# A change to a kernel

A Trainium2 kernel in raw Bass. Each change is traced through the code before it is run; then its result is given, and at the end why.

## The inputs

From the reference program:

~~~python
kernel_name = 'mk_seq_preln_d2_jaxref_r8_e67c14'
~~~

The reference program's inputs, by name, type and shape:

~~~text
L0_attn_tokens: float32 [8, 256, 128]
L0_attn_Wq: float32 [128, 256]
L0_attn_Wkv: float32 [128, 1280]
L0_attn_Wout: float32 [1024, 128]
L0_ffn_w_gate: int32 [384, 128]
L0_ffn_w_up: int32 [384, 128]
L0_ffn_w_down: int32 [128, 384]
L1_attn_W: float32 [128]
L1_attn_U: float32 [128]
L1_attn_time_mix_k: float32 [1, 1, 128]
L1_attn_time_mix_v: float32 [1, 1, 128]
L1_attn_time_mix_r: float32 [1, 1, 128]
L1_attn_Wk: float32 [128, 128]
L1_attn_Wv: float32 [128, 128]
L1_attn_Wr: float32 [128, 128]
L1_attn_Wo: float32 [128, 128]
L1_ffn_router_w: float32 [128, 8]
L1_ffn_router_b: float32 [8]
L1_ffn_w1: float32 [8, 128, 512]
L1_ffn_b1: float32 [8, 512]
L1_ffn_w2: float32 [8, 512, 128]
L1_ffn_b2: float32 [8, 128]
~~~

## The kernel

This version passes the check below. Parts that the changes do not touch are left out, as marked.

~~~python
from contextlib import ExitStack
import concourse.bass as bass
from concourse import mybir
F32 = mybir.dt.float32
BF16 = mybir.dt.bfloat16
I32 = mybir.dt.int32
U32 = mybir.dt.uint32
ALU = mybir.AluOpType
ACT = mybir.ActivationFunctionType
AX = mybir.AxisListType
P = 128
BATCH, T = 8, 256
TOKENS = BATCH * T
TILES = TOKENS // P
TPB = T // P
LN_EPS = 1e-5
HEADS, DK, DV = 16, 16, 64
# ... lines 18 to 20 left out
class At:
# ... lines 22 to 25 left out
    def count(self, per, k=0):
        n = self.c * per + k
        return max(n, 0) if isinstance(self.i, int) else self.i * (2 * per) + n
# ... lines 29 to 49 left out
def rsqrt(nc, link, y, x, a, yi, xi):
    rsqrt_guess(nc, link, yi, xi)
    for _ in range(3):
# ... lines 53 to 55 left out
def attention_phase(nc, x_in, Wq, Wkv, Wout, ident_in, pick_in, sel_in, halves_in, x_res, sem_of, load_next, prepare_next, ahead, wkv):
    with ExitStack() as ctx:
        def sb(name, shape, dt=F32):
            return ctx.enter_context(nc.sbuf_tensor("at_" + name, shape, dt))
        def bank(name, shape=(P, 512)):
            return ctx.enter_context(nc.psum_tensor("at_" + name, list(shape), F32))
        sem = sem_of("at")
# ... lines 63 to 66 left out
        ident = sb("ident", [P, P])
# ... lines 68 to 88 left out
        OUT, QK, VS = slice(0, 32), slice(32, 96), slice(96, 128)
# ... lines 90 to 100 left out
        xt, g_bank, u_bank, y_bank = (sim[j // 2][:, j % 2, :] for j in range(4))
# ... lines 102 to 123 left out
        LAST = BATCH - 1
        @block.sync
        def _(sp):
            sp.dma_start(xr[:, 0:Q4, :], x_tiles[:, 0:Q4, :]).then_inc(x_loaded[0], 16)
            sp.dma_start(ident[:, :], ident_in).then_inc(ident_loaded, 16)
            for s, src in enumerate((Wq.rearrange("p (h d) -> p h d", h=HEADS), kv_view[:, :, 0:DK])):
                for g in range(GROUPS_QK):
                    for p in range(2):
                        at = 8 * g + 4 * p
                        sp.dma_start(w_qk[:, s, g, :].rearrange("p (h e d) -> p h e d", e=2, d=DK)[:, :, p, :],
                                     src[:, at:at + 4, :]).then_inc(w_qk_loaded, 16)
# ... lines 135 to 139 left out
        def _(pe):
            mm = nc.tensor.matmul
            def transpose_x(b, bank):
                pe.wait_ge(xn_ready, b + 1)
                for t in range(TPB):
                    last = nc.tensor.transpose(bank[:, t * P:(t + 1) * P], xn[:, t, :], ident[:, :])
                last.then_inc(tx_done, 1)
            def project_qk(b, s, bank):
                pe.wait_ge(xT_ready, b + 1)
                for g in range(GROUPS_QK):
                    last = mm(bank[:, g * T:(g + 1) * T], w_qk[:, s, g, :], xnT[b % 2][:, :], start=True, stop=True)
                last.then_inc(qk_done, 1)
            def project_v(b, j, bank):
                t, half = j // 2, j % 2
                mm(bank[:, :], xnT[b % 2][:, t * P:(t + 1) * P], w_v[:, half * 512:(half + 1) * 512],
                   start=True, stop=True).then_inc(v_done, 1)
            def norms(out_of, qk_of, bank):
                turns = ()
                if out_of is not None:
                    pe.wait_ge(osq_ready, QUADS * (out_of + 1))
                    turns += (0, 1)
                if qk_of is not None:
                    pe.wait_ge(qk_ready, 2 * qk_of + 2)
                    turns += (2,)
                for u in turns:
                    for g in range(4):
                        x = sq_qk[:, g, :] if u == 2 else osq[out_of % 2][:, 2 * g + u, :]
                        last = mm(bank[32 * g:32 * (g + 1), 0:T], pick[:, u, :], x, start=u == turns[0], stop=u == turns[-1])
                last.then_inc(ns_done, 1)
            def transpose_norms(n, bank):
                pe.wait_ge(ns_copied, n)
                for t in range(TPB):
                    last = nc.tensor.transpose(bank[:, T + t * P:T + (t + 1) * P], squares[:, t * P:(t + 1) * P], ident[:, :])
                last.then_inc(nst_done, 1)
            def scores(Q):
# ... lines 175 to 177 left out
                for j in range(TPB):
                    for h in range(4):
                        if Q and j == 0 and h % 2 == 0:
                            pe.wait_ge(attn_ready, 2 * Q - 1 + h // 2)
                        at = slice(32 * h, 32 * (h + 1))
                        last = mm(sim[h // 2][:, h % 2, j * T:(j + 1) * T], k[b % 2][n % 2][at, n // 2, j * P:(j + 1) * P],
                                  q[b % 2][at, n // 2, :], start=True, stop=True)
                        if j and h % 2:
                            last.then_inc(sim_done, 1)
            def values(Q):
# ... lines 188 to 192 left out
                for half in range(2):
                    pe.wait_ge(attn_ready, 2 * Q + half + 1)
                    for j in range(TPB):
                        for e in range(2):
                            h = 4 * n + 2 * half + e
                            last = mm(av[e * DV:(e + 1) * DV, half * T:(half + 1) * T], v_raw[b % 2][:, j, h * DV:(h + 1) * DV],
# ... lines 199 to 205 left out
            def spread(b, j, bank):
                pe.wait_ge(fT_ready, b + 1)
                for e in range(2):
                    last = mm(bank[:, e * T:(e + 1) * T], sel[:, 2 * j + e, :], fT[:, :], start=True, stop=True)
                last.then_inc(bc_done, 1)
            def output(b, bank):
                pe.wait_ge(on_ready, 4 * b + 4)
                for t in range(TPB):
                    for s in range(PAIRS):
                        last = mm(bank[:, t * P:(t + 1) * P], ob[b % 3][:, s, t * P:(t + 1) * P], w_out[:, s, :],
                                  start=s == 0, stop=s == PAIRS - 1)
                last.then_inc(out_done, 1)
            def attend(Q, between=None):
                if Q + 1 < QUADS * BATCH:
                    scores(Q + 1)
                if between is not None:
                    between()
                values(Q)
            def slot(b):
                nxt, far, old = b + 1 <= LAST, b + 2 <= LAST, b > 1
# ... lines 226 to 297 left out
            o, last = LAST - 1, LAST
# ... lines 299 to 305 left out
            ahead.up(pe, 0, 0, u_bank)
# ... lines 307 to 312 left out
            ahead.up(pe, 0, 1, u_bank)
# ... lines 314 to 316 left out
            ahead.up(pe, 0, 2, u_bank)
# ... lines 318 to 321 left out
            ahead.up(pe, 1, 0, u_bank)
# ... lines 323 to 326 left out
            ahead.up(pe, 1, 1, u_bank)
# ... lines 328 to 330 left out
            ahead.up(pe, 1, 2, u_bank)
# ... lines 332 to 344 left out
        def _(act):
# ... lines 346 to 404 left out
            def slot(b):
                nxt, far = b + 1 <= LAST, b + 2 <= LAST
# ... lines 407 to 440 left out
            for b in range(BATCH):
                if b == LAST - 1:
# ... lines 443 to 448 left out
            copy_fT(LAST - 1, m2)
# ... lines 450 to 456 left out
            tanh(LAST)
            ahead.normalize_f(act, 2)
            ahead.silu_of(act, 1, 1, g_bank)
            copy_fT(LAST, m2)
            ahead.copy_f(act, 2, xt)
            ahead.silu_of(act, 1, 2, g_bank)
            ahead.normalize_w(act, 0)
# ... lines 464 to 468 left out
        def _(dve):
            v = nc.vector
            link = Chain(dve, dve_chain)
            def normalize_x(b):
                if b:
                    dve.wait_ge(tx_done, b)
                for t in range(TPB):
                    at = TPB * b + t
                    last = v.tensor_scalar(xn[:, t, :], xr[:, at, :], mv[:, at, 0:1], rstd[:, at:at + 1], ALU.subtract, ALU.mult)
                last.then_inc(xn_ready, 1)
            def read_norms(n, out_of, qk_of, bank):
# ... lines 480 to 485 left out
                if out_of is not None:
                    last = v.tensor_tensor(z[:, OUT].rearrange("p (t g c) -> p t g c", t=TPB, g=4), sums_in[:, :, :, 0:4],
                                           r4[out_of % 3][:, :, :].rearrange("p t (g c) -> p t g c", g=4), ALU.mult)
                if qk_of is not None:
                    last = v.tensor_copy(z[:, QK].rearrange("p (t g c) -> p t g c", t=TPB, g=4), sums_in[:, :, :, 4:12])
                last.then_inc(ns_read, 1)
            def reduce_v(b, t):
# ... lines 493 to 495 left out
                at = VS.start + t * HEADS
                v.reduce_sum(z[:, at:at + HEADS], sq_v[:, t, :].rearrange("p (h d) -> p h d", d=DV), AX.X).then_inc(vsum_ready, 1)
            def scale_v(b, half):
# ... lines 499 to 502 left out
                v.tensor_tensor(heads, heads, key_factor[b % 2][:, :, own].unsqueeze(3).to_broadcast([P, TPB, HEADS // 2, DV]),
# ... lines 504 to 514 left out
            def residual(b, bank):
                dve.wait_ge(out_done, b + 1)
                at = x_res[:, b * T:(b + 1) * T]
                v.tensor_tensor(at, at, bank[:, 0:T], ALU.add).then_inc(x1_ready, 1)
# ... lines 519 to 521 left out
            def slot(b):
                nxt, far, old = b + 1 <= LAST, b + 2 <= LAST, b > 1
# ... lines 524 to 533 left out
                if b == LAST:
# ... lines 535 to 547 left out
                if b == LAST:
                    ahead.inverse_deviations(link, ahead.of_ffn, 0, 2 * TPC, ahead.ln_f_ready)
# ... lines 550 to 552 left out
                if b == LAST - 1:
# ... lines 554 to 582 left out
            o, last = LAST - 1, LAST
            scale_ob(o, 0, of_last[0])
            scale_ob(o, 1, of_last[1])
            ahead.hidden(dve, 0, 0, u_bank)
# ... lines 587 to 589 left out
            ahead.hidden(dve, 0, 1, u_bank)
            read_norms(BATCH + 2, last, None, m1)
            ahead.inverse_deviations(link, ahead.of_ffn, 2 * TPC, 3 * TPC, ahead.ln_f_ready)
            ahead.hidden(dve, 0, 2, u_bank)
# ... lines 594 to 598 left out
            ahead.hidden(dve, 1, 0, u_bank)
            ahead.inverse_deviations(link, ahead.of_mix, 0, TPC, ahead.ln_ready)
            ahead.hidden(dve, 1, 1, u_bank)
            scale_ob(last, 0, of_end[0])
            scale_ob(last, 1, of_end[1])
            ahead.hidden(dve, 1, 2, u_bank)
# ... lines 605 to 610 left out
            ahead.inverse_deviations(link, ahead.of_mix, 2 * TPC, 3 * TPC, ahead.ln_ready)
            residual(last, m1)
        @block.gpsimd
        def _(pool):
# ... lines 615 to 620 left out
            g.tensor_copy(ident16[:, :], ident[:, :]).then_inc(consts_ready, 1)
# ... lines 622 to 630 left out
            def inverse_norms(n, out_of, qk_of):
                pool.wait_ge(ns_read, n)
                if qk_of is not None:
                    pool.wait_ge(vsum_ready, 2 * qk_of + 2)
                at = slice(0 if out_of is not None else QK.start, VS.stop if qk_of is not None else OUT.stop)
                x, y, a = zx[:, at], zy[:, at], za[:, at]
                link(g.tensor_scalar(x, z[:, at], NORM_FLOOR, None, ALU.max))
                link(g.tensor_scalar(y.bitcast(I32), x.bitcast(I32), -0.5, RSQRT_MAGIC, ALU.mult, ALU.add))
                for _ in range(3):
# ... lines 640 to 643 left out
                if qk_of is not None:
# ... lines 645 to 650 left out
                if out_of is not None:
# ... lines 652 to 667 left out
            def slot(b):
                nxt = b + 1 <= LAST
# ... lines 670 to 677 left out
            for b in range(BATCH):
                if b == LAST - 1:
                    prepare_next(pool, nc.gpsimd)
                slot(b)
            inverse_norms(BATCH + 2, LAST, None)
            factors(LAST)
CHUNKS = 4
TPC = TILES // CHUNKS
CW = TPC * P
# ... lines 687 to 689 left out
class FfnInputs:
    def __init__(self, ctx, nc):
# ... lines 692 to 694 left out
        self.ident = ctx.enter_context(nc.sbuf_tensor("ff_ident", [P, P], F32))
        self.loaded, self.w_ready = (ctx.enter_context(nc.semaphore(n)) for n in ("ff_loaded", "ff_w_ready"))
    def load(self, sp, w_gate_t, w_up_t, w_down_t, ident_in):
# ... lines 698 to 701 left out
        sp.dma_start(self.ident[:, :], ident_in).then_inc(self.loaded, 16)
# ... lines 703 to 709 left out
class WkvInputs:
    def __init__(self, ctx, nc):
        def sb(name, shape):
            return ctx.enter_context(nc.sbuf_tensor("wk_" + name, shape, F32))
        self.w = {m: sb("w_" + m, [P, P]) for m in ("k", "v", "r", "o")}
        self.w_old = {m: sb("w_old_" + m, [P, P]) for m in MIX}
        self.ident, self.minus = sb("ident", [P, P]), sb("minus", [P, P])
        self.cols, self.keep = sb("cols", [P, 5]), sb("keep", [P, 3])
        self.minus_u = sb("minus_u", [P, 1])
        self.loaded, self.prepared = (
            ctx.enter_context(nc.semaphore("wk_" + n)) for n in ("loaded", "prepared"))
    def load(self, sp, W, U, mixes, weights_t, ident_in):
# ... lines 722 to 725 left out
        sp.dma_start(self.ident[:, :], ident_in).then_inc(self.loaded, 16)
    def prepare(self, pool, g):
        pool.wait_ge(self.loaded, 160)
        g.tensor_scalar(self.keep[:, :], self.cols[:, 2:5], -1.0, 1.0, ALU.mult, ALU.add).then_inc(self.prepared, 1)
        g.tensor_scalar(self.minus[:, :], self.ident[:, :], -1.0, None, ALU.mult).then_inc(self.prepared, 1)
# ... lines 731 to 737 left out
EXPERTS, EXPERT_HIDDEN, CAPACITY = 8, 512, 320
SLOTS = EXPERTS * CAPACITY
# ... lines 740 to 743 left out
ROW = P + 2 * EXPERTS
FAR = 1e6
def moe_consts(np):
    tokens = np.arange(TILES, dtype=np.float32) * P + np.arange(P, dtype=np.float32)[:, None]
    return {
        "iota": np.tile(np.arange(EXPERTS, dtype=np.float32), (P, 1)),
        "tri": np.triu(np.ones((P, P), np.float32)),
        "tokens": tokens,
    }
class MoeInputs:
    def __init__(self, ctx, nc):
        def sb(name, shape):
            return ctx.enter_context(nc.sbuf_tensor("mo_" + name, shape, F32))
        self.ident, self.tri32 = sb("ident", [P, P]), sb("tri32", [P, P])
        self.iota, self.tokens = sb("iota", [P, EXPERTS]), sb("tokens", [P, TILES])
        self.rw, self.rb = sb("rw", [P, EXPERTS]), sb("rb", [P, EXPERTS])
        self.b1_rows, self.b2 = sb("b1_rows", [EXPERTS * KB, P]), sb("b2", [P, EXPERTS * P])
# ... lines 761 to 765 left out
        self.blank_ready, self.emptied, self.zeroed = (
            ctx.enter_context(nc.semaphore("mo_" + n)) for n in ("blank_ready", "emptied", "zeroed"))
        self.consts_loaded, *self.w1_loaded = (ctx.enter_context(nc.semaphore(n)) for n in ("mo_consts", "mo_w1_0", "mo_w1_1"))
        self.w2_loaded = [ctx.enter_context(nc.semaphore(f"mo_w2_{i}")) for i in range(2)]
    def load(self, sp, a):
        for dst, src in ((self.ident[:, :], a["c_ident"]), (self.rw[:, :], a["router_w"]), (self.tri32[:, :], a["tri"]),
# ... lines 772 to 779 left out
    def make_blanks(self, g):
        g.memset(self.empty[:, :, 0:P + EXPERTS], 0.0).then_inc(self.blank_ready, 1)
        g.memset(self.empty[:, :, P + EXPERTS:ROW], FAR).then_inc(self.blank_ready, 1)
# ... lines 783 to 790 left out
    def load_w1(self, sp, a, e):
        sp.dma_start(self.w1[e.par][:, :], a["w1"][bass.ds(e.count(1), 1), :, :].rearrange("e p h -> (e p) h")).then_inc(
            self.w1_loaded[e.par], 16)
    def load_w2(self, sp, a, e):
        sp.dma_start(self.w2[e.par][:, :, :], a["w2"][bass.ds(e.count(1), 1), :, :].rearrange(
            "e (k p) d -> p (e k) d", p=P)).then_inc(self.w2_loaded[e.par], 16)
def normal_tiles(sb, n):
    return {"stats": sb("stats", [P, n, 6]), "mv": sb("mv", [P, n, 2]), "var": sb("var", [P, n]),
            "rstd": sb("rstd", [P, n]), "a": sb("a", [P, n]), "shift": sb("shift", [P, n])}
class Ahead:
    def __init__(self, ctx, nc, ffn, x_res):
        def sb(name, shape):
            return ctx.enter_context(nc.sbuf_tensor("ah_" + name, shape, F32))
        def sem(name):
            return ctx.enter_context(nc.semaphore("ah_" + name))
        self.nc, self.ffn, self.x_res = nc, ffn, x_res
        self.xf, self.xfT = sb("xf", [P, TPC, P]), [sb(f"xfT{i}", [P, CW]) for i in range(2)]
# ... lines 808 to 825 left out
    def transpose(self, src, xt, done):
        for a in range(TPC):
            last = self.nc.tensor.transpose(xt[:, a * P:(a + 1) * P], src(a), self.ffn.ident[:, :])
# ... lines 829 to 835 left out
    def gate(self, pe, c, k, bank):
# ... lines 837 to 839 left out
        self.nc.tensor.matmul(bank, self.ffn.w_gu[:, 0, k * P:(k + 1) * P], self.xfT[c % 2][:, :], start=True,
                              stop=True).then_inc(self.gate_done, 1)
    def up(self, pe, c, k, bank):
        pe.wait_ge(self.xfT_ready, c + 1)
        if HB * c + k:
            pe.wait_ge(self.h_ready, HB * c + k)
        self.nc.tensor.matmul(bank, self.ffn.w_gu[:, 1, k * P:(k + 1) * P], self.xfT[c % 2][:, :], start=True,
                              stop=True).then_inc(self.up_done, 1)
# ... lines 848 to 856 left out
    def normalize(self, dst, c, t, at, done):
        for a in range(TPC):
            n = c * TPC + a
            last = self.nc.scalar.activation(dst(a), self.x_res[:, n * P:(n + 1) * P], ACT.Identity,
                                             bias=t["shift"][:, at + a:at + a + 1], scale=t["rstd"][:, at + a:at + a + 1])
# ... lines 862 to 867 left out
    def normalize_w(self, act, c):
        act.wait_ge(self.ln_ready, c + 1)
        if c:
            act.wait_ge(self.tw_done, c)
        self.normalize(lambda a: self.xw[:, a, :], c, self.of_mix, 2 * c * TPC, self.xw_ready)
    def copy_f(self, act, c, xt):
# ... lines 874 to 876 left out
        self.nc.scalar.copy(self.xfT[c % 2][:, :], xt).then_inc(self.xfT_ready, 1)
# ... lines 878 to 887 left out
    def hidden(self, dve, c, k, bank):
        dve.wait_ge(self.silu_ready, HB * c + k + 1)
        dve.wait_ge(self.up_done, HB * c + k + 1)
        if c:
            dve.wait_ge(self.down_done, c)
        self.nc.vector.tensor_tensor(self.h[:, k, :], self.silu[k][:, :], bank, ALU.mult).then_inc(self.h_ready, 1)
# ... lines 894 to 899 left out
    def statistics(self, link, t, at, c):
        for a in range(TPC):
            n = c * TPC + a
            link.done(self.nc.vector.bn_stats(t["stats"][:, at + a, :], self.x_res[:, n * P:(n + 1) * P]))
# ... lines 904 to 910 left out
    def inverse_deviations(self, link, t, first, end, done):
        nc = self.nc
        var, rstd, a = (t[n][:, first:end] for n in ("var", "rstd", "a"))
        link.wait()
        link(nc.vector.tensor_scalar(var, t["mv"][:, first:end, 1], LN_EPS, None, ALU.add))
        rsqrt(nc, link, rstd, var, a, rstd.bitcast(I32), var.bitcast(I32))
        self.shifts(t, first, end, done)
    def shifts(self, t, first, end, done):
        self.nc.vector.scalar_tensor_tensor(t["shift"][:, first:end], t["mv"][:, first:end, 0], -1.0, t["rstd"][:, first:end],
                                            ALU.mult, ALU.mult).then_inc(done, 1)
class RouteState:
    def __init__(self, ctx, nc):
        def sb(name, shape, dt=F32):
            return ctx.enter_context(nc.sbuf_tensor("ro_" + name, shape, dt))
# ... lines 925 to 927 left out
def mid_phase(nc, ahead, wkv, moe, state, x_res, sem_of, load_next):
    with ExitStack() as ctx:
        def sb(name, shape, dt=F32):
            return ctx.enter_context(nc.sbuf_tensor("mi_" + name, shape, dt))
        def bank(name):
            return ctx.enter_context(nc.psum_tensor("mi_" + name, [P, 512], F32))
        sem = sem_of("mi")
        NB = CW // T
        LAST = CHUNKS - 1
# ... lines 937 to 951 left out
        iota, tokens, rwt, rb = moe.iota, moe.tokens, moe.rw, moe.rb
        tri, ones = sb("tri", [P, P], BF16), sb("ones", [P, P], BF16)
        low_iota, bound = (sb(n, [P, EXPERTS]) for n in ("low_iota", "bound"))
        slot_base, one_row, centring, rwc = (
            sb("slot_base", [P, EXPERTS]), sb("one_row", [1, P]), sb("centring", [P, P]), sb("rwc", [P, EXPERTS]))
        xmT = sb("xmT", [P, CW])
        WIDE = 2 * TPC
        wide = lambda n: sb(n, [P, WIDE, EXPERTS])
        logits, expd, eq, cand, masked, over, slot = (
            wide(n) for n in ("logits", "expd", "eq", "cand", "masked", "over", "slot"))
        hot, prod = (sb(n, [P, 2, WIDE, EXPERTS]) for n in ("hot", "prod"))
        mask = sb("mask", [P, TILES, EXPERTS], BF16)
# ... lines 964 to 967 left out
        xt, g_bank, u_bank, d_bank, v_bank, r_bank, yf_bank, yw_bank = (
            bank(n) for n in ("xt", "g", "u", "d", "v", "r", "yf", "yw"))
        ROUTED = ((0, 2 * TPC), (2 * TPC, 3 * TPC), (3 * TPC, TILES))
        def route_bank(r):
            first, end = ROUTED[r]
            bank_of = u_bank if r == len(ROUTED) - 1 else g_bank
            return bank_of[:, 0:(end - first) * EXPERTS].rearrange("p (t e) -> p t e", e=EXPERTS)
# ... lines 975 to 979 left out
        pp_ready, sums_ready, v_used, totals = sem("pp_ready"), sem("sums_ready"), sem("v_used"), sem("totals")
        u_ready, e_ready = sem("u_ready"), sem("e_ready")
        gate_part, log_gate, gated = sem("gate_part"), sem("log_gate"), sem("gated")
        log_ready, inv_ready, scaled_ready, rw_ready, out_done, xw_added = (
            sem("log_ready"), sem("inv_ready"), sem("scaled_ready"), sem("rw_ready"), sem("out_done"), sem("xw_added"))
        var_ready, log_var, seed_ready = sem("var_ready"), sem("log_var"), sem("seed_ready")
        logits_done, shifted, exp_ready = sem("logits_done"), sem("shifted"), sem("exp_ready")
        mask_ready, counts_done, routed = sem("mask_ready"), sem("counts_done"), sem("routed")
# ... lines 988 to 995 left out
        def _(sp):
            load_next(sp)
        @block.gpsimd
        def _(pool):
# ... lines 1000 to 1003 left out
            moe.make_blanks(g)
            g.memset(ones[:, :], 1.0).then_inc(consts, 1)
            g.memset(one_row[:, :], 1.0).then_inc(consts, 1)
            pool.wait_ge(moe.consts_loaded, 16 * 8)
            g.tensor_scalar(centring[:, :], moe.ident[:, :], -1.0 / P, None, ALU.add).then_inc(consts, 1)
            g.tensor_copy(tri[:, :], moe.tri32[:, :]).then_inc(consts, 1)
            g.tensor_scalar(low_iota[:, :], iota[:, :], -float(EXPERTS), None, ALU.add).then_inc(consts, 1)
            g.tensor_scalar(slot_base[:, :], iota[:, :], float(CAPACITY), -1.0, ALU.mult, ALU.add).then_inc(consts, 1)
            g.tensor_scalar(bound[:, :], iota[:, :], float(CAPACITY), CAPACITY - 1.0, ALU.mult, ALU.add).then_inc(consts, 1)
            pool.wait_ge(moe.emptied, 16)
            for r, (first, end) in enumerate(ROUTED):
                pool.wait_ge(routed, r + 1)
                pool.wait_ge(xm_ready, end // TPC)
                for k in range(2):
                    for t in range(first, end):
                        g.indirect_dma_start(moe.slots, bass.IndirectOffsetOnAxis(put[:, k, t:t + 1], 0), rows[:, t, :], None,
                                             bounds_check=SLOTS - 1, oob_is_err=False).then_inc(scattered, 16)
        @block.tensor
        def _(pe):
            mm = nc.tensor.matmul
            def transpose_m(c):
                pe.wait_ge(xw_added, c + 1)
                if c == 0:
                    pe.wait_ge(xfT_ready, CHUNKS)
                elif c < LAST:
# ... lines 1029 to 1039 left out
            def project(m, c, dst):
                mm(by_batch(dst), w_old[m][:, :], xwT[c % 2][:, :, 0:T], start=True, stop=False)
                return mm(by_batch(dst), w[m][:, :], xwT[c % 2][:, :, 1:T + 1], start=False, stop=True)
            def project_k(c):
                pe.wait_ge(wkv.prepared, 9)
                pe.wait_ge(ahead.prepared, 3)
                pe.wait_ge(xwT_ready, c + 1)
                if c:
                    pe.wait_ge(u_ready, 4 * c)
                project("k", c, d_bank).then_inc(k_done, 1)
            def subtract_max(c):
                pe.wait_ge(pp_ready, c + 1)
                mm(by_batch(d_bank), minus[:, :], pp[:, :, 0:T], start=False, stop=True, skip_group_check=True).then_inc(d_done, 1)
            def project_v(c):
                pe.wait_ge(xwT_ready, c + 1)
                if c:
                    pe.wait_ge(v_used, c)
                project("v", c, v_bank).then_inc(v_done, 1)
            def project_r(c):
                if c:
                    pe.wait_ge(rw_ready, c)
                project("r", c, r_bank).then_inc(r_done, 1)
            def gate(c, k, bank):
                pe.wait_ge(ahead.xfT_ready, c + 1)
                pe.wait_ge(ahead.silu_ready, HB * c + max(k - 1, 0))
                mm(bank[:, :], ahead.ffn.w_gu[:, 0, k * P:(k + 1) * P], ahead.xfT[c % 2][:, :], start=True,
                   stop=True).then_inc(ahead.gate_done, 1)
# ... lines 1067 to 1072 stand in the diff
            def output(c):
                pe.wait_ge(rw_ready, c + 1)
                if c:
                    pe.wait_ge(xw_added, c)
                else:
                    pe.wait_ge(ahead.silu_ready, HB * CHUNKS)
                for a in range(TPC):
                    done = mm(yw_bank[:, a * P:(a + 1) * P], flat(rw)[:, a * P:(a + 1) * P], w["o"][:, :], start=True, stop=True)
                done.then_inc(out_done, 1)
            def centre():
                pe.wait_ge(consts, 10)
                pe.wait_ge(ahead.silu_ready, HB * CHUNKS)
                mm(g_bank[:, 0:EXPERTS], centring[:, :], rwt[:, :], start=True, stop=True).then_inc(centred, 1)
            def logit(c):
                pe.wait_ge(rwc_ready, 1)
                pe.wait_ge(xmT_ready, c + 1)
                if c == LAST:
                    pe.wait_ge(ahead.h_ready, HB * CHUNKS)
                elif c > 1:
                    pe.wait_ge(routed, group_of(c))
                at = c * TPC - ROUTED[group_of(c)][0]
# ... lines 1094 to 1111 stand in the diff
            project_v(0)
            project_r(0)
            up(2, 0, u_bank)
            up(2, 1, yf_bank)
            project_k(1)
            transpose_f(3)
            project_v(1)
            up(2, 2, u_bank)
            gate(3, 0, g_bank)
            subtract_max(1)
            gate(3, 1, yw_bank)
            gate(3, 2, g_bank)
            ahead.down(pe, 2, yf_bank[:, :])
            output(0)
            project_r(1)
            up(3, 0, u_bank)
            centre()
# ... lines 1129 to 1157 stand in the diff
            def normalize_m(c):
                act.wait_ge(ahead.ln_ready, c + 3)
                ahead.normalize(lambda a: rows[:, c * TPC + a, 0:P], c, ln, (2 * c + 3) * TPC, xm_ready)
            def copy_m(c):
                act.wait_ge(tm_done, c + 1)
                if c:
                    act.wait_ge(logits_done, c)
                nc.scalar.copy(xmT[:, :], xt[:, :]).then_inc(xmT_ready, 1)
            def weigh(c, half):
                act.wait_ge(d_done, c + 1)
                exps = ((full(e1b), full(e2b)), (full(e1), e2))[half]
                below, above = ((decay[:, 0:1], decay[:, 1:2]), (cols[:, 1:2], minus_u[:, :]))[half]
                if c and half:
                    act.wait_ge(totals, c)
# ... lines 1172 to 1186 left out
            def invert(c):
                act.wait_ge(totals, c + 1)
# ... lines 1189 to 1205 left out
            def exp_logits(r):
                n = ROUTED[r][1] - ROUTED[r][0]
                act.wait_ge(shifted, r + 1)
                if r:
                    act.wait_ge(routed, r)
                nc.scalar.activation(expd[:, 0:n, :], logits[:, 0:n, :], ACT.Exp).then_inc(exp_ready, 1)
            nc.scalar.preload_act_table_set("natural_log_exp_and_others")
            act.wait_ge(consts, 3)
            ahead.normalize_w(act, 1)
            weigh(0, 0)
            ahead.copy_w(act, 1, xt[:, :])
            weigh(0, 1)
            gate(0)
            ahead.normalize_f(act, 3)
            invert(0)
            open_gate(0)
            ahead.copy_f(act, 3, xt[:, :])
            for k, bank_of in enumerate((g_bank, yw_bank, g_bank)):
                ahead.silu_of(act, 3, k, bank_of[:, :])
            nc.scalar.preload_act_table_set("natural_log_exp_and_others")
            weigh(1, 0)
            weigh(1, 1)
            act.wait_ge(centred, 1)
# ... lines 1229 to 1236 stand in the diff
            normalize_m(0)
            weigh(2, 0)
# ... lines 1239 to 1250 stand in the diff
            copy_m(2)
            seeds(2)
            gate(3)
            normalize_m(2)
            invert(3)
            open_gate(3)
            exp_logits(1)
            copy_m(3)
            seeds(3)
            normalize_m(3)
            exp_logits(2)
        @block.vector
        def _(dve):
            v = nc.vector
# ... lines 1265 to 1270 left out
            def add_output(c):
                dve.wait_ge(out_done, c + 1)
                ahead.add(c, yw_bank[:, :], xw_added)
                dve.wait_ge(xw_added, c + 1)
                ahead.statistics(link, ln, (2 * c + 3) * TPC, c)
                ahead.averages(link, ln, *norm_columns(c)).then_inc(var_ready, 1)
            def inverse_deviations(c):
                first, end = norm_columns(c)
                var, rstd, a, y = ln["mv"][:, first:end, 1], ln["rstd"][:, first:end], ln["a"][:, first:end], seed[:, first:end]
                dve.wait_ge(seed_ready, c + 1)
                link(stt(a, var, LN_EPS, y, ALU.add, ALU.mult))
                link(stt(a, a, -0.5, y, ALU.mult, ALU.mult))
                link(stt(rstd, a, 1.5, y, ALU.add, ALU.mult))
                ahead.shifts(ln, first, end, ahead.ln_ready)
            def running_max(c):
                dve.wait_ge(k_done, c + 1)
                if c:
                    dve.wait_ge(d_done, c)
                for b in range(NB):
                    done = v.tensor_tensor_scan(pp[:, b, 1:T + 1], decay[:, 1:2].to_broadcast([P, T]), by_batch(d_bank)[:, b, :],
                                                MIN_P, ALU.add, ALU.max)
# ... lines 1292 to 1298 stand in the diff
                for n, src in enumerate((ev, e2b)):
                    for b in range(NB):
                        done = v.tensor_tensor_scan(sums[:, n, b, 1:T + 1], e1b[:, b, :], src[:, b, :], 0.0, ALU.mult, ALU.add)
# ... lines 1302 to 1307 stand in the diff
                dve.wait_ge(sums_ready, 2 * c + 2)
                link(tt(past[:, :, :, :], sums[:, :, :, 0:T], e1[:, :, :].unsqueeze(1).to_broadcast([P, 2, NB, T]), ALU.mult))
                dve.wait_ge(v_used, c + 1)
                tt(total_of[:, :, :, :], past[:, :, :, :], here[:, :, :, :], ALU.add).then_inc(totals, 1)
            def gate(c):
                dve.wait_ge(gate_part, 3 * c + 3)
                stt(r_bank[:, :], r_bank[:, :], 0.0, soft[:, :], ALU.min, ALU.subtract).then_inc(log_gate, 1)
            def finish(c):
                dve.wait_ge(inv_ready, c + 1)
                dve.wait_ge(totals, c + 1)
                tt(scaled[:, :, :, :], total_of[:, :, :, :], inv_den[:, :, :].unsqueeze(1).to_broadcast([P, 2, NB, T]),
                   ALU.mult).then_inc(scaled_ready, 1)
                dve.wait_ge(scaled_ready, c + 1)
# ... lines 1321 to 1325 left out
            def shape_of(r):
                return [P, ROUTED[r][1] - ROUTED[r][0], EXPERTS]
            def shift(r):
                first, end = ROUTED[r]
                n, shape = end - first, shape_of(r)
                own = logits[:, 0:n, :]
                dve.wait_ge(logits_done, end // TPC)
                for c in range(first // TPC, end // TPC):
                    at, to = c * TPC - first, (2 * c + 3) * TPC
                    link(tt(own[:, at:at + TPC, :], route_bank(r)[:, at:at + TPC, :],
                            ln["rstd"][:, to:to + TPC].unsqueeze(2).to_broadcast([P, TPC, EXPERTS]), ALU.mult))
                link(tt(own, own, rb[:, :].unsqueeze(1).to_broadcast(shape), ALU.add))
                link(v.reduce_max(top[:, 0:n], own, AX.X))
                tt(own, own, top[:, 0:n].unsqueeze(2).to_broadcast(shape), ALU.subtract).then_inc(shifted, 1)
                dve.wait_ge(shifted, r + 1)
            def choose(r):
                first, end = ROUTED[r]
                n, shape = end - first, shape_of(r)
                every = lambda t: t[:, 0:n].unsqueeze(2).to_broadcast(shape)
                low = low_iota[:, :].unsqueeze(1).to_broadcast(shape)
                own = lambda t: t[:, 0:n, :]
                link(stt(own(cand), own(logits), 0.0, low, ALU.is_equal, ALU.mult))
                for k in range(2):
                    if k:
                        dve.wait_ge(exp_ready, r + 1)
                        link(stt(own(masked), hot[:, 0, 0:n, :], -2.0, own(expd), ALU.mult, ALU.add))
                        link(v.reduce_max(best[:, 0:n], own(masked), AX.X))
                        link(tt(own(eq), own(masked), every(best), ALU.is_equal))
                        link(tt(own(cand), own(eq), low, ALU.mult))
                    link(v.tensor_reduce(expert[:, 0:n], own(cand), AX.X, ALU.min))
                    link(tt(hot[:, k, 0:n, :], low, every(expert), ALU.is_equal))
                tt(mask[:, first:end, :], hot[:, 0, 0:n, :], hot[:, 1, 0:n, :], ALU.add).then_inc(mask_ready, 1)
            def softmax(r):
                first, end = ROUTED[r]
# ... lines 1360 to 1362 left out
                link.done(tt(rows[:, first:end, P:P + EXPERTS], expd[:, 0:n, :], denom[:, 0:n].unsqueeze(2).to_broadcast(shape), ALU.mult))
                link.done(stt(rows[:, first:end, P + EXPERTS:ROW], hot[:, 1, 0:n, :], float(TOKENS),
                              tokens[:, first:end].unsqueeze(2).to_broadcast(shape), ALU.mult, ALU.add))
            def place(r):
                first, end = ROUTED[r]
                n, shape = end - first, shape_of(r)
                own = lambda t: t[:, 0:n, :]
                both = [P, 2, n, EXPERTS]
                dve.wait_ge(counts_done, r + 1)
                link(tt(own(over), route_bank(r), bound[:, :].unsqueeze(1).to_broadcast(shape), ALU.is_gt))
                link(stt(own(slot), own(over), FAR, route_bank(r), ALU.mult, ALU.add))
                link(tt(prod[:, :, 0:n, :], hot[:, :, 0:n, :], own(slot).unsqueeze(1).to_broadcast(both), ALU.mult))
                link(v.reduce_sum(place_of[:, :, 0:n], prod[:, :, 0:n, :], AX.X))
                v.tensor_copy(put[:, :, first:end], place_of[:, :, 0:n]).then_inc(routed, 1)
                dve.wait_ge(routed, r + 1)
            dve.wait_ge(consts, 3)
            running_max(0)
            ahead.statistics(link, ahead.of_ffn, LAST * TPC, LAST)
            link.done(ahead.averages(link, ahead.of_ffn, LAST * TPC, TILES))
            ahead.inverse_deviations(link, ahead.of_ffn, LAST * TPC, TILES, ahead.ln_f_ready)
            states(0)
            total(0)
            ahead.hidden(dve, 2, 0, u_bank[:, :])
            gate(0)
            ahead.hidden(dve, 2, 1, yf_bank[:, :])
            running_max(1)
            ahead.hidden(dve, 2, 2, u_bank[:, :])
# ... lines 1390 to 1420 stand in the diff
            finish(3)
# ... lines 1422 to 1429 stand in the diff
            place(2)
def moe_phase(nc, inputs, state, a, out, x_res, sem_of):
    with ExitStack() as ctx:
        def sb(name, shape, dt=F32):
            return ctx.enter_context(nc.sbuf_tensor("mo_" + name, shape, dt))
        def bank(name):
            return ctx.enter_context(nc.psum_tensor("mo_" + name, [P, 512], F32))
        sem = sem_of("mo")
        slots, answers, emptied, zeroed = inputs.slots, inputs.answers, inputs.emptied, inputs.zeroed
        SPP = SLOTS // P
        ident, b1_rows, b2, w1, w2 = inputs.ident, inputs.b1_rows, inputs.b2, inputs.w1, inputs.w2
        consts_loaded, w1_loaded, w2_loaded = inputs.consts_loaded, inputs.w1_loaded, inputs.w2_loaded
        b1 = sb("b1", [P, EXPERTS * KB])
        xe, xeT = sb("xe", [P, SPP, P]), sb("xeT", [P, SLOTS])
        meta = sb("meta", [P, EXPERTS, 3, 2 * EXPERTS])
        to, gate = sb("to", [P, EXPERTS * 3], U32), sb("gate", [P, EXPERTS * 3])
# ... lines 1446 to 1464 left out
        def _(sp):
# ... lines 1466 to 1469 left out
            by_expert = slots[:, P:ROW].rearrange("(e s) d -> s e d", e=EXPERTS)
            for n, (at, r) in enumerate(SLOT_TILES):
                sp.dma_start(meta[0:r, :, n, :], by_expert[at:at + r, :, :]).then_inc(meta_loaded, 16)
            def body(e):
                sp.wait_ge(up_done, e.count(KB, KB))
                inputs.load_w1(sp, a, e + 2)
                sp.wait_ge(down_done, e.count(1, 1))
# ... lines 1477 to 1480 left out
            for i in range(2):
                sp.wait_ge(ye_out[i], 16 * 3 * (EXPERTS // 2))
            for c in range(CHUNKS):
                for k in range(2):
                    at = k * TOKENS + c * CW
                    sp.dma_start(got[:, k, c * TPC:(c + 1) * TPC, :],
                                 answers[at:at + CW, :].rearrange("(a p) d -> p a d", p=P)).then_inc(got_loaded[c], 16)
        @block.gpsimd
        def _(pool):
            g = nc.gpsimd
            pool.wait_ge(zeroed, 32)
            for e in range(EXPERTS):
                pool.wait_ge(ye_ready, e + 1)
                for n, (_, r) in enumerate(SLOT_TILES):
# ... lines 1495 to 1497 left out
        def _(pe):
            mm = nc.tensor.matmul
            pe.wait_ge(consts_loaded, CONSTS)
            nc.tensor.transpose(h_bank[0][:, 0:EXPERTS * KB], b1_rows[:, :], ident[0:EXPERTS * KB, 0:EXPERTS * KB]).then_inc(b1_done, 1)
            def transpose_slots(g):
# ... lines 1503 to 1505 left out
                for n in range(GROUP):
                    last = nc.tensor.transpose(slot_banks[g % 2][:, n * P:(n + 1) * P], xe[:, g * GROUP + n, :], ident[:, :])
                last.then_inc(te_done, 1)
            def up(e):
                pe.wait_ge(w1_loaded[e.par], e.half(16, 16))
                for k in range(KB):
                    pe.wait_ge(gelu_ready, e.count(KB, k - KB + 1))
                    mm(h_bank[k][:, 0:CAPACITY], w1[e.par][:, k * P:(k + 1) * P], xeT[:, bass.ds(e.count(CAPACITY), CAPACITY)],
                       start=True, stop=True).then_inc(up_done, 1)
            def down(e):
                pe.wait_ge(y_read, e.count(1, -1))
                pe.wait_ge(gelu_ready, e.count(KB, KB))
                pe.wait_ge(w2_loaded[e.par], e.half(16, 16))
                for n, (at, r) in enumerate(SLOT_TILES):
                    for k in range(KB):
                        done = mm(y_bank[e.par][0:r, n * P:(n + 1) * P], hT[e.par][:, k, at:at + r], w2[e.par][:, k, :],
                                  start=k == 0, stop=k == KB - 1)
                done.then_inc(down_done, 1)
            def body(e, last=False):
                if not last:
                    up(e + 1)
                down(e)
            pe.wait_ge(b1_ready, 1)
            for g in range(GROUPS):
                if g == 1:
                    pe.wait_ge(xeT_ready, 1)
                    up(At(0, 0))
# ... lines 1533 to 1542 left out
        def _(act):
            act.wait_ge(b1_done, 1)
            nc.scalar.copy(b1[:, :], h_bank[0][:, 0:EXPERTS * KB]).then_inc(b1_ready, 1)
            act.wait_ge(b1_ready, 1)
            def gelu(e):
                act.wait_ge(down_done, e.count(1, -1))
                for k in range(KB):
                    act.wait_ge(up_done, e.count(KB, k + 1))
                    nc.scalar.activation(hT[e.par][:, k, :], h_bank[k][:, 0:CAPACITY], ACT.Gelu,
                                         bias=b1[:, bass.ds(e.count(KB, k), 1)]).then_inc(gelu_ready, 1)
# ... lines 1553 to 1566 left out
        def _(dve):
            v = nc.vector
            dve.wait_ge(meta_loaded, 16 * 3)
            for e in range(EXPERTS):
                for q, dst in ((0, gate), (EXPERTS, to)):
# ... lines 1572 to 1574 left out
            def body(e):
                dve.wait_ge(down_done, e.count(1, 1))
                dve.wait_ge(ye_out[e.par], e.half(48))
                bias = b2[:, bass.ds(e.count(P), P)]
                for n, (_, r) in enumerate(SLOT_TILES):
                    done = v.tensor_tensor(ye[e.par][0:r, n, :], y_bank[e.par][0:r, n * P:(n + 1) * P], bias[0:r, :], ALU.add)
                done.then_inc(y_read, 1)
                dve.wait_ge(y_read, e.count(1, 1))
                for n, (_, r) in enumerate(SLOT_TILES):
                    done = v.tensor_scalar(ye[e.par][0:r, n, :], ye[e.par][0:r, n, :], gate[0:r, bass.ds(e.count(3, n), 1)], None, ALU.mult)
                done.then_inc(ye_ready, 1)
            dve.wait_ge(meta_read, EXPERTS)
# ... lines 1587 to 1600 left out
def attention_consts(np):
# ... lines 1602 to 1606 left out
    for part in range(3):
        for h in range(HEADS):
            at = DV * (h % 2)
            sel[part * HEADS + h, h // 2, at:at + DV] = 1
    half = (np.arange(P) // DK) % 2
    halves = np.stack([1 - half, half], 1).astype(np.float32)
    return {"ident": np.eye(P, dtype=np.float32), "pick": pick, "sel": sel, "halves": halves}
def two_layer_program(nc, a, out):
    with ExitStack() as ctx:
        def sem_of(phase):
            return lambda name: ctx.enter_context(nc.semaphore(f"{phase}_{name}"))
        x_res = ctx.enter_context(nc.sbuf_tensor("x_res", [P, TILES * P], F32))
        moe = {n: a["L1_ffn_" + n] for n in ("router_w", "router_b", "w1", "b1", "w2", "b2")}
        moe.update(c_ident=a["ident"], iota=a["iota"], tri=a["tri"], tokens=a["tokens"])
        ffn_inputs, wkv_inputs = FfnInputs(ctx, nc), WkvInputs(ctx, nc)
        ahead = Ahead(ctx, nc, ffn_inputs, x_res)
        def load_ffn_and_wkv(sp):
            ffn_inputs.load(sp, a["L0_ffn_w_gate"], a["L0_ffn_w_up"], a["L0_ffn_w_down"], a["ident"])
            wkv_inputs.load(sp, a["L1_attn_W"], a["L1_attn_U"], [a["L1_attn_time_mix_" + m] for m in "kvr"],
                            [a["L1_attn_W" + m] for m in "kvro"], a["ident"])
# ... lines 1627 to 1630 left out
        def load_moe(sp):
            moe_inputs.load(sp, moe)
            moe_inputs.clear(sp)
        attention_phase(nc, a["L0_attn_tokens"], a["L0_attn_Wq"], a["L0_attn_Wkv"], a["L0_attn_Wout"],
                        a["ident"], a["pick"], a["sel"], a["halves"], x_res, sem_of, load_ffn_and_wkv, prepare, ahead, wkv_inputs)
        moe_inputs, state = MoeInputs(ctx, nc), RouteState(ctx, nc)
        mid_phase(nc, ahead, wkv_inputs, moe_inputs, state, x_res, sem_of, load_moe)
        moe_phase(nc, moe_inputs, state, moe, out, x_res, sem_of)
# ... lines 1639 to 1658 left out
~~~

## The check

Each version is built for the chip and then run in the instruction-level simulator with its race detector on. The run must end, and the outputs must be finite and agree with the reference within bounds. A version can fail by a data race, a semaphore race, a deadlock, NaN or inf, wrong values, a read of memory that it has not written, or a refusal by the build. The simulator fills memory that was never written with NaN and refuses most reads of bytes that still belong to an earlier tile.

## Change 1, to the kernel above

~~~diff
--- before.py
+++ after.py
@@ -1067,6 +1067,8 @@
             def up(c, k, bank):
                 if bank is yf_bank and formed(c - 1):
                     pe.wait_ge(xf_added, c)
+                if bank is yw_bank:
+                    pe.wait_ge(xw_added, c - 2)
                 pe.wait_ge(ahead.h_ready, HB * c + max(k - 1, 0))
                 mm(bank[:, :], ahead.ffn.w_gu[:, 1, k * P:(k + 1) * P], ahead.xfT[c % 2][:, :], start=True,
                    stop=True).then_inc(ahead.up_done, 1)
@@ -1094,18 +1096,29 @@
                 for a in range(TPC):
                     last = mm(route_bank(group_of(c))[:, at + a, :], xmT[:, a * P:(a + 1) * P], rwc[:, :], start=True, stop=True)
                 last.then_inc(logits_done, 1)
+            def count_before(r):
+                first, end = ROUTED[r]
+                n = end - first
+                pe.wait_ge(shifted, r + 1)
+                pe.wait_ge(mask_ready, r)
+                place = route_bank(r)
+                mm(place, one_row[0:1, :], slot_base[0:1, :].unsqueeze(1).to_broadcast([1, n, EXPERTS]), start=True, stop=False)
+                for t in range(first):
+                    mm(place, ones[:, :], mask[:, t:t + 1, :].to_broadcast([P, n, EXPERTS]), start=False, stop=False)
             def count(r):
                 first, end = ROUTED[r]
                 n = end - first
                 pe.wait_ge(mask_ready, r + 1)
                 place = route_bank(r)
-                mm(place, one_row[0:1, :], slot_base[0:1, :].unsqueeze(1).to_broadcast([1, n, EXPERTS]), start=True, stop=False)
                 mm(place, tri[:, :], mask[:, first:end, :], start=False, stop=False)
-                for t in range(end - 1):
-                    at = max(t - first + 1, 0)
+                for t in range(first, end - 1):
+                    at = t - first + 1
                     last = mm(place[:, at:n, :], ones[:, :], mask[:, t:t + 1, :].to_broadcast([P, n - at, EXPERTS]),
                               start=False, stop=t == end - 2)
                 last.then_inc(counts_done, 1)
+            def stay_busy(n):
+                for _ in range(n):
+                    mm(yw_bank[:, :], moe.ident[:, :], ahead.xfT[0][:, :], start=True, stop=True)
             project_k(0)
             subtract_max(0)
             transpose_w(1)
@@ -1129,29 +1142,35 @@
             transpose_m(0)
             logit(0)
             up(3, 1, yf_bank)
+            up(3, 2, yw_bank)
             transpose_w(2)
+            project_k(2)
             project_v(2)
-            project_k(2)
-            up(3, 2, u_bank)
             subtract_max(2)
             ahead.down(pe, 3, yf_bank[:, :])
             output(1)
             project_r(2)
             transpose_m(1)
             logit(1)
+            stay_busy(2)
             transpose_w(3)
+            project_k(3)
             project_v(3)
-            project_k(3)
+            count_before(0)
+            count(0)
+            subtract_max(3)
             output(2)
-            subtract_max(3)
-            count(0)
             project_r(3)
             transpose_m(2)
             logit(2)
+            pe.wait_ge(totals, LAST + 1)
+            stay_busy(2)
+            count_before(1)
             output(3)
             count(1)
             transpose_m(3)
             logit(3)
+            count_before(2)
             count(2)
         @block.scalar
         def _(act):
@@ -1229,8 +1248,8 @@
             nc.scalar.copy(rwc[:, :], g_bank[:, 0:EXPERTS]).then_inc(rwc_ready, 1)
             copy_m(0)
             seeds(0)
+            ahead.normalize_w(act, 2)
             gate(1)
-            ahead.normalize_w(act, 2)
             ahead.copy_w(act, 2, xt[:, :])
             invert(1)
             open_gate(1)
@@ -1239,12 +1258,12 @@
             weigh(2, 1)
             copy_m(1)
             seeds(1)
+            ahead.normalize_w(act, 3)
             gate(2)
-            ahead.normalize_w(act, 3)
             ahead.copy_w(act, 3, xt[:, :])
+            exp_logits(0)
             invert(2)
             open_gate(2)
-            exp_logits(0)
             normalize_m(1)
             weigh(3, 0)
             weigh(3, 1)
@@ -1292,7 +1311,7 @@
                     if b < NB - 1:
                         link.done(done)
                 done.then_inc(pp_ready, 1)
-            def states(c):
+            def states(c, between=None):
                 dve.wait_ge(e_ready, 4 * c + 2)
                 dve.wait_ge(v_done, c + 1)
                 link(tt(full(ev), full(e2b), by_batch(v_bank), ALU.mult))
@@ -1302,6 +1321,8 @@
                         if b < NB - 1:
                             link.done(done)
                     done.then_inc(sums_ready, 1)
+                    if n == 0 and between:
+                        between()
             def total(c):
                 dve.wait_ge(e_ready, 4 * c + 4)
                 tt(here[:, 0, :, :], e2, by_batch(v_bank), ALU.mult).then_inc(v_used, 1)
@@ -1390,31 +1411,28 @@
             finish(0)
             add_ffn(2)
             add_output(0)
-            states(1)
-            inverse_deviations(0)
+            states(1, lambda: inverse_deviations(0))
             total(1)
             ahead.hidden(dve, 3, 0, u_bank[:, :])
             gate(1)
             ahead.hidden(dve, 3, 1, yf_bank[:, :])
-            ahead.hidden(dve, 3, 2, u_bank[:, :])
+            ahead.hidden(dve, 3, 2, yw_bank[:, :])
             running_max(2)
             finish(1)
             add_ffn(3)
             add_output(1)
             dve.wait_ge(consts, 10)
-            states(2)
-            inverse_deviations(1)
+            states(2, lambda: inverse_deviations(1))
+            shift(0)
             total(2)
+            choose(0)
             gate(2)
-            shift(0)
+            running_max(3)
             finish(2)
-            running_max(3)
-            choose(0)
             softmax(0)
             place(0)
             add_output(2)
-            states(3)
-            inverse_deviations(2)
+            states(3, lambda: inverse_deviations(2))
             total(3)
             gate(3)
             shift(1)
@@ -1422,8 +1440,8 @@
             choose(1)
             add_output(3)
             softmax(1)
+            place(1)
             inverse_deviations(3)
-            place(1)
             shift(2)
             choose(2)
             softmax(2)
~~~

### Trace

1. Hunks in order.
   - `up` gains a wait on `xw_added` for `yw_bank`.
   - `count` is split into `count_before` (start matmul plus the sums over earlier tiles) and `count`. `stay_busy` writes `yw_bank` from `moe.ident` and `ahead.xfT[0]`.
   - PE order: `up(3, 2, ...)` moves earlier, to `yw_bank`. `project_k` goes before `project_v` for 2 and 3. `count_before`/`count`, `subtract_max(3)`, a `totals` wait and two `stay_busy(2)` are placed.
   - ACT: `normalize_w(2)` and `(3)` precede `gate(1)` and `(2)`; `exp_logits(0)` precedes `invert(2)`.
   - DVE: `states` takes a callback after its first scan group. `hidden(3, 2)` reads `yw_bank`. `shift(0)`, `choose(0)`, `running_max(3)` and `place(1)` move.

2. Can `up(3, 2, yw_bank)` overwrite `output(0)` before it is read? The wait is `xw_added >= 3 - 2 = 1`, and `add_output(0)` passes `xw_added` to `ahead.add(c, yw_bank[:, :], xw_added)`, then itself waits for `c + 1`. The read is therefore over. The earlier `gate(3, 1, yw_bank)` data was released by `output(0)`'s `silu_ready` wait for HB * CHUNKS. With HB = 3, implied by the three k calls, the other wait is `h_ready >= 9 + 1 = 10`, that is `hidden(3, 0)`.

3. Can `output(1)` overwrite `yw_bank` while `hidden(3, 2)` reads it? `output(1)` waits `rw_ready >= 2` and `xw_added >= 1`. `rw_ready` reaching 2 belongs to `finish(1)`, whose DVE work stands after `hidden(3, 2)` and `running_max(2)`. The Trainium skill gives the DVE a strict FIFO. `ahead.down(pe, 3, ...)` also precedes `output(1)` and consumes `h[2]`; its wait lines are left out. The explicit `inv_ready`/`scaled_ready` waits in `finish` come later still. No overlap follows from printed lines.

4. Does the bank change upset `u_bank`? `hidden(3, 0)` is now its last FFN reader, and `logit(3)` still waits `h_ready >= 12`. That is later than needed, so safe.

5. First `stay_busy(2)`: it has no wait of its own. The preceding `transpose_m(1)` waits `xw_added >= 2`, so `add_output(1)` has read `yw_bank`, and `output(2)` is a later PE write. Second one: `transpose_m(2)` waits `xw_added >= 3`, so `output(2)` has been read; `output(3)` follows on PE. Operands: `moe.ident` is ordered by `centre()`'s `consts >= 10`, since Pool increments after `consts_loaded >= 128`. `xfT[0]` was last written by `copy_f(2)` in the attention phase, and `copy_f(3)` goes to `xfT[1]`. The shapes are 128x128 by 128x512 fp32, one bank. Legal.

6. Split count, arithmetic. ROUTED with TPC = 4 is (0,8), (8,12), (12,16). Formerly `t < first` gave `at = 0`, n tiles wide; `count_before` does exactly that for 0, 8 and 12 tiles. Then `range(first, end - 1)` uses `at = t - first + 1`: for r = 1, t = 8, 9, 10 gives 1, 2, 3, with stop at t = 10 = end - 2. For r = 0, t = 0..6. For r = 2, t = 12, 13, 14. The sums are identical; only their order changes.

7. Does another start matmul clear the bank between the two halves? The Trainium skill's PSUM page says a starting matmul clears the written bits of its whole bank over the quadrants it writes. Between `count_before(1)` on `g_bank` and `count(1)` stands only `output(3)`, on `yw_bank`. For r = 0 and r = 2 nothing stands between. The groups stay whole.

8. Does `count_before` overwrite logits still being read? It waits `shifted >= r + 1`, raised by the last instruction of `shift(r)`, after linked reads of `route_bank(r)`. `choose` reads `logits` in SBUF, not the bank. `place(r)` reads the bank only after `counts_done >= r + 1`. `logit(2)` reuses `g_bank` after `routed >= 1`. The masks read by `count_before(1)` are tiles 0..7 under `mask_ready >= 1`; `choose(1)` concurrently writes 8..11, different bytes. `count_before(2)` reads 0..11 under `mask_ready >= 2`.

9. Deadlock, chunk 1. ACT `normalize_w(2)` needs `ln_ready >= 3`. DVE supplies it from `inverse_deviations(0)` inside `states(1)`, which needs `seed_ready >= 1` from `seeds(0)`, placed before. `states(1)` needs `e_ready >= 6`, from `weigh(1, 0)`, earlier on ACT. Then `total(1)` and `hidden(3, 0)` release `up(3, 2)`. `gate(1)` on ACT follows `normalize_w(2)`, so DVE's `gate(1)` and `hidden(3, 1)` proceed. Then `transpose_w(2)`, `copy_w(2)`, `project_k(2)` (`u_ready >= 8` from `weigh(1, *)`) feed `running_max(2)`. No cycle.

10. Chunk 2. `states(2)` needs `weigh(2, 0)`, with `subtract_max(2)` after `running_max(2)`: all earlier. The callback needs `seeds(1)`, after `copy_m(1)` and `transpose_m(1)`, with `add_output(1)` done. Its `ln_ready = 4` frees `normalize_w(3)`, then `transpose_w(3)` and `copy_w(3)`. `shift(0)` has `logits_done >= 2` from `logit(1)`; `exp_logits(0)` follows `copy_w(3)`, and `choose(0)` needs only `exp_ready >= 1`. `project_v(3)` needs `v_used >= 3` from `total(2)`, ahead of `choose(0)`. PE then passes `count(0)` with `mask_ready = 1`. `running_max(3)` has `project_k(3)` already issued, so `subtract_max(3)` proceeds. `invert(2)` has `totals >= 3`, so `finish(2)` and `output(2)` go on.

11. Does moving `running_max(3)` expose `e1b`/`e2b` to `weigh(3, 0)`? That needs `d_done >= 4`, hence `pp_ready >= 4`. `total(2)` already waited `sums_ready >= 6`, so the scans of `states(2)` are complete. Reuse of `pp` is guarded by `d_done >= 3`.

12. Chunk 3. `pe.wait_ge(totals, 4)` needs `total(3)`: before it `place(0)` (count(0) issued), `add_output(2)` (`output(2)` issued), `seed_ready >= 3` (`copy_m(2)` after `transpose_m(2)`, issued). Then `shift(1)` gives `shifted = 2` for `count_before(1)`, after `gate(3)`, whose `project_r(3)` is earlier. `choose(1)` needs `exp_logits(1)`, with `routed >= 1` and `open_gate(3)` fed. `add_output(3)` needs `output(3)`, before `count(1)`. `place(1)` needs `count(1)`, which has `mask_ready = 2`. `inverse_deviations(3)` then needs `seeds(3)` through `transpose_m(3)`, which follows `count(1)` and has `xw_added = 4`. `shift(2)` follows. No cycle.

13. Callback inside `states`: it uses the DVE chain between two scan groups. The n = 1 scans read `e1b` and `e2b` and write `sums[:, 1]`; the callback touches `ln` and `seed` columns. `ev` was linked. `total` still counts `2 * c + 2`. Chain's body is left out; its uses here have the same form as elsewhere. `softmax` before `place` still drains the chain before `routed`.

14. Forecast: no fault found. The riskiest new access is the unguarded `stay_busy` write to `yw_bank`, closed by `pe.wait_ge(xw_added, c + 1)` in `transpose_m`. Next is `output(1)` over `hidden(3, 2)`, closed by `pe.wait_ge(rw_ready, c + 1)`. The version should pass; residual doubt sits in the left-out lines.

Verdict before the run: it passes the check (chance of passing: 87 in 100).

### Result

The version passed the check. It also gave the right result on a Trainium2 chip.

## Why change 1 passed

A near version failed with a data race:

~~~text
PsumBankConflict: PSUM bank conflict (core 0): PE WRITE(mi_v) and the earlier DVE READ(mi_v) both use PSUM bank 4, partitions 0-31, and nothing orders them: the earlier instruction is DVE instruction #422 and engine PE is only synchronized with DVE instructions through #409.
Prior Instruction I-4089 : DVE TensorTensor wait:S[mi_v_done]>=3 out=[dt.float32@mi_ev_set:[[512, 128], [1, 512]]] in=[dt.float32@mi_e2b_set:[[512, 128], [1, 512]], dt.float32@mi_v_set:[[512, 128], [1, 512]]] op=AluOpType.mult  update:S[mi_chain]++1
[cut]
~~~

From that version to this one:

~~~diff
--- before.py
+++ after.py
@@ -1119,5 +1119,5 @@
             def stay_busy(n):
                 for _ in range(n):
-                    mm(v_bank[:, :], moe.ident[:, :], ahead.xfT[0][:, :], start=True, stop=True)
+                    mm(yw_bank[:, :], moe.ident[:, :], ahead.xfT[0][:, :], start=True, stop=True)
             project_k(0)
             subtract_max(0)
@@ -1153,5 +1153,4 @@
             transpose_m(1)
             logit(1)
-            pe.wait_ge(v_used, 2)
             stay_busy(2)
             transpose_w(3)
~~~

The riskiest addition is `stay_busy`, whose matmuls write a whole PSUM bank and whose result nobody reads. It holds because of the bank it takes and where its calls stand. The first call follows `transpose_m(1)`, which printed `pe.wait_ge(xw_added, c + 1)` makes wait for 2; `add_output(1)` has then finished reading `yw_bank`, and the next owner, `output(2)`, is a later PE write. The second call follows `transpose_m(2)`, with `xw_added` at 3.

The near version wrote `v_bank`. Its message names a PE write of `mi_v` against a DVE read, a TensorTensor that waits `S[mi_v_done]>=3` and multiplies `mi_e2b_set` by `mi_v_set`: the line `link(tt(full(ev), full(e2b), by_batch(v_bank), ALU.mult))` of `states(2)`. Its added `pe.wait_ge(v_used, 2)` is met by `total(1)`, before `states(2)` reads chunk 2's values, so nothing ordered that read before the write. Likely the write is the first `stay_busy(2)`; the message does not name the PE instruction. The rule, from the message, is that a PE write and a DVE read of one bank and partitions must be ordered; the PSUM page says such a collision raises an error on the chip. The near version on a chip: not run.

The trace in hindsight. The forecast was right. Step 5 decided it: it ties both `stay_busy` calls to `xw_added` at 2 and 3, which recounts correctly. Step 3 leaned partly on the left-out wait of `ahead.down` and on `rw_ready`, whose increment is left out; the run found no race there. Step 13 rested on the left-out body of Chain; the pass settles that doubt for the simulator, and the chip gave the right result. Step 6 recounts: 0, 8 and 12 earlier tiles, stop at `end - 2`.

To carry over. When filler matmuls are added to keep the PE busy, check that a wait already passed on the PE covers the last read of the chosen bank by another engine, for the current chunk and not an earlier one.
